# A change to a kernel

A Trainium2 kernel in raw Bass. Each change is traced through the code before it is run; then its result is given, and at the end why.

## The kernel

This version passes the check below. Parts that the changes do not touch are left out, as marked.

~~~python
from contextlib import ExitStack
import concourse.bass as bass
from concourse import mybir
F32 = mybir.dt.float32
BF16 = mybir.dt.bfloat16
F16 = mybir.dt.float16
U32 = mybir.dt.uint32
I32 = mybir.dt.int32
ALU = mybir.AluOpType
ACT = mybir.ActivationFunctionType
AX = mybir.AxisListType
P = 128
D = 128
HID = 512
# ... lines 15 to 17 left out
K = 3
T = 4096
NTT = T // P
NS = NTT // 4
NPH = 4
SEQS = ((0, 1, 2, 3), (4, 5, 6, 7), (0, 1, 2), (3, 4, 5, 6, 7))
AT = tuple(4 * s[0] for s in SEQS)
NT = tuple(4 * len(s) for s in SEQS)
FULL = K * NT[0] + E
NTL = (FULL, K * NTT + E - 1 - FULL) + tuple((K * n * P + E * (P - 1)) // P for n in NT[2:])
NG = tuple((n + 3) // 4 for n in NTL)
TILE0 = tuple(sum(NTL[:n]) for n in range(NPH))
GROUP0 = tuple(sum(NG[:n]) for n in range(NPH))
MT, ML = max(NT), max(NTL)
HS = 3
FRONT = (HS, 3, 2, 3)
GA = tuple(-((E * (P - 1) - (K * (AT[1] * (n == 1) + 4 * f) - FULL * (n == 1)) * P) // P) // 4 for n, f in enumerate(FRONT))
NA = tuple(4 * g for g in GA)
MID = NA[1] + K * (AT[1] + 4) + E - FULL
GM = -((E * (P - 1) - K * NT[0] * P) // P) // 4
NM = 4 * GM
# ... lines 39 to 45 stand in the diff
NW = 3
NXL = 3
NYS = 4
# ... lines 49 to 55 left out
TILES = [(n, k) for n in range(NPH) for k in range(NTL[n])]
GROUPS = [(n, g) for n in range(NPH) for g in range(NG[n])]
NI = len(TILES)
NSC = 8
def size(n, g):
    return min(4, NTL[n] - 4 * g)
# ... lines 62 to 118 left out
TABLES_B = [("V", "Z0", 0), ("A", "Z", 1), ("V", "Z1", 1), ("V", "Z2", 2), ("V", "Z2'", 3), ("V", "Z3", 3), ("V", "Y0", 4), ("V", "Y1", 5),
            ("V", "Y2", 6), ("V", "Y3", 7)]
# ... lines 121 to 126 stand in the diff
    def put(engines, i, kind, s, p):
        for x in engines:
# ... lines 129 to 135 left out
    for s in range(NS):
        for engines, kind, at in CHAIN:
            put(engines, TILE0[1] + at[s], kind, s, 1)
# ... lines 139 to 208 left out
def ring():
    used, last = {}, {}
    free, now, n = [0] * 4, -1, 0
    def take(step, count):
        nonlocal n
        for u in range(count):
            b = min(range(4), key=lambda x: (free[x], (x - n) % 4))
            used.setdefault(step, []).append((4 + b, last.get(b)))
            last[b] = (step, u)
            free[b] = emptied(now, step, u) + 1
# ... lines 219 to 224 stand in the diff
            if next_group(i) is not None:
                take(("X", next_group(i), 0), 1)
# ... lines 227 to 229 left out
USED, LAST = ring()
AIR = 6
def pool_dmas():
# ... lines 233 to 244 left out
    for kind, s in POOL:
        n, q = listed(s, 1 if kind == "K" else 0)
# ... lines 247 to 253 stand in the diff
        j["k", x] = len(j)
    return j
NTH = pool_dmas()
BY_PE = ((3, 0, 4), (5, 0, 4), (7, 0, 2))
class Tick:
    def __init__(self, sem):
        self.sem, self.n = sem, 0
    def on(self, i):
        i.then_inc(self.sem, 1)
        self.n += 1
        return self.n
def macaron_kernel(nc, a, out):
    with ExitStack() as ctx:
        def sb(name, shape, dt=F32):
            return ctx.enter_context(nc.sbuf_tensor(name, shape, dt))
        def sem(name):
            return ctx.enter_context(nc.semaphore(name))
        psum = [ctx.enter_context(nc.psum_tensor(f"ps{i}", [P, 512], F32)) for i in range(8)]
# ... lines 272 to 277 left out
        yk = nc.dram_tensor("yk", [K * NT[3] * P, D], F32, kind="Internal").ap()
# ... lines 279 to 282 left out
        X = sb("X", [P, NTT, D])
        XN = sb("XN", [P, NTT, DXW])
# ... lines 285 to 290 left out
        ident = sb("ident", [P, P])
        LT = sb("LT", [P, P], BF16)
        ones = sb("ones", [P, P], BF16)
        ioei, ioe = sb("ioei", [P, EX], I32), sb("ioe", [P, EX])
        capi, cap = sb("capi", [P, EX], I32), sb("cap", [P, EX])
        ioci, ioc = sb("ioci", [P, NTT], I32), sb("ioc", [P, NTT])
# ... lines 297 to 303 stand in the diff
        V, IX, WHO = sb("V", [P, NTT, 8]), sb("IX", [P, NTT, 8], U32), sb("WHO", [P, NTT, K])
        OH16 = sb("OH16", [P, NTT, K, E], BF16)
# ... lines 306 to 326 left out
        gl = sb("gl", [P, 1])
        one = sb("one", [P, EX])
        pad = sb("pad", [P, DXW])
# ... lines 330 to 343 left out
        dV, eV = sb("dV", [P, MT, K]), sb("eV", [P, MT, K])
        sV, rV = sb("sV", [P, MT]), sb("rV", [P, MT])
        WK = sb("WK", [P, NTT, K])
        SX = [None] + [sb(f"SX{n}", [P, K, NT[n]], U32) for n in range(1, NPH)]
        RC = [None, None] + [sb(f"RC{n}", [P, 2, E]) for n in range(2, NPH)]
# ... lines 349 to 357 left out
        EF = [None] + [sb(f"EF{n}", [P, NTL[n]]) for n in range(1, NPH)]
        eB, eD, eW, eR = ([sb(f"{x}{n}", [1, NTL[n]], U32) for n in range(NPH)] for x in ("eB", "eD", "eW", "eR"))
# ... lines 360 to 370 stand in the diff
        TE = [b[:, :].bitcast(F16)[:, 0:4 * K * NA[0]].rearrange("p (t k i) -> p t k i", k=K, i=NA[0])
              for b in tg[0:4] + ag[0:4]]
        s_x = [sem(f"s_x{i}") for i in range(NS)]
        s_wg, s_v, s_bur, s_bor, s_b3, s_wdn, s_bd = (sem(n) for n in (
            "s_wg", "s_v", "s_bur", "s_bor", "s_b3", "s_wdn", "s_bd"))
        s_dv, s_pool = sem("s_dv"), sem("s_pool")
        s_iota, s_id, s_lt, s_cst, s_bp, s_ac, s_but, s_bu, s_wcp = (sem(n) for n in (
            "s_iota", "s_id", "s_lt", "s_cst", "s_bp", "s_ac", "s_but", "s_bu", "s_wcp"))
        s_xn, s_tp, s_te, s_lg, s_m, s_ct, s_sx, s_taba, s_tab, s_dV, s_eV, s_sy, s_ep = (sem(n) for n in (
            "s_xn", "s_tp", "s_te", "s_lg", "s_m", "s_ct", "s_sx", "s_taba", "s_tab", "s_dV", "s_eV", "s_sy", "s_ep"))
        s_l0, s_wc, s_xna, s_xnb, s_xnc, s_m0, s_ct0, s_sl0, s_ck, s_end, s_tab0, s_or, s_os, s_oh, s_ot, s_inv, s_sg = (
            sem(n) for n in ("s_l0", "s_wc", "s_xna", "s_xnb", "s_xnc", "s_m0", "s_ct0", "s_sl0", "s_ck", "s_end", "s_tab0",
                             "s_or", "s_os", "s_oh", "s_ot", "s_inv", "s_sg"))
        s_x1 = [sem(f"s_x1{j}") for j in range(4)]
        s_air = [sem(f"s_air{j}") for j in range(AIR)]
        s_xp0, s_xh0 = sem("s_xp0"), sem("s_xh0")
        s_pad = [None] + [sem(f"s_pad{n}") for n in range(1, NPH)]
        s_wup, s_wt0 = sem("s_wup"), sem("s_wt0")
        s_xl = [sem(f"s_xl{i}") for i in range(NXL)]
        s_xp, s_xh, s_row, s_up, s_h, s_dn, s_Y = (sem(n) for n in (
            "s_xp", "s_xh", "s_row", "s_up", "s_h", "s_dn", "s_Y"))
        s_ys = [sem(f"s_ys{i}") for i in range(NYS)]
        s_cb = [sem(f"s_cb{q}") for q in range(4)]
        s_l1, s_l2, s_n1, s_t1, s_e1, s_g2, s_i2, s_a2, s_c1, s_du, s_c2, s_t3, s_l3, s_n3 = (sem(n) for n in (
            "s_l1", "s_l2", "s_n1", "s_t1", "s_e1", "s_g2", "s_i2", "s_a2", "s_c1", "s_du", "s_c2", "s_t3", "s_l3", "s_n3"))
        s_t4, s_e4, s_g5, s_i5, s_a5, s_u5, s_wp, s_wt, s_wo, s_wb, s_p7, s_X = (sem(n) for n in (
# ... lines 397 to 402 stand in the diff
        def drained(use):
            (kind, s, p), u = use
            r, c = rank(s, p), s + 1
            if kind == "X":
                n, g = GROUPS[s]
                return (s_xh0, single(n, 4 * g + p) + 1) if 4 * g < singles(n) else (s_xh, s - n - 1)
            return {"T": (s_te, r), "L": (s_m, r), "K": (s_sx, s + 2), "KA": (s_ck, 2), "KB": (s_sl0, 2),
                    "IA": (s_sg, 1), "IB": (s_sg, 2), "KC": (s_sl0, 3), "IC": (s_sg, 3), "A1": (s_e1, c), "A2": ((s_a2, c), (s_c1, 2 * c - 1))[u % 2],
                    "A3": (s_n3, c), "A4": (s_e4, c), "A5": ((s_a5, s_u5)[u % 2], c), "A7": (s_X, c), "W0": (s_wt, 1),
                    "W1": (s_wb, 2), "B": (s_bu, 1), "WC": (s_wc, 2)}[kind]
# ... lines 413 to 416 left out
        def through(j):
            return landings(range(max(0, j - AIR + 1), j + 1))
        def landed(m):
            n, g = GROUPS[m]
            if n == 0:
                return landings([NTH["x", k] for k in range(4 * g, 4 * g + size(n, g))])
            return [(s_xl[m % NXL], 16 * sum(size(*GROUPS[x]) for x in range(NG[0], m + 1)
                                             if x % NXL == m % NXL and GROUPS[x][1]))]
# ... lines 425 to 431 left out
        def scattered(n, count):
            return through(NTH["s", n, 4 * K * count - 1])
# ... lines 434 to 437 left out
        def stored(m):
            n, g = GROUPS[m]
            if n < 3:
                return [(s_ys[m % NYS], 16 * sum(len(homes(*GROUPS[x])) * (2 if GROUPS[x][1] == NG[GROUPS[x][0]] - 1 else 1)
                                                 for x in range(m % NYS, m + 1, NYS)))]
            return landings([NTH["k", k] for k in range(4 * g, 4 * g + size(n, g))])
# ... lines 444 to 449 left out
        def _(e):
            pad_at = {}
            def load_x(q):
                e.dma_start(X[:, 4 * q:4 * q + 4, :], xv[:, 4 * q:4 * q + 4, :]).then_inc(s_x[q], 16)
# ... lines 454 to 462 left out
            for q in SEQS[0]:
# ... lines 464 to 467 left out
            e.dma_start(BD[:], a["ffn_bdown"].rearrange("(o e) d -> o (e d)", o=1).to_broadcast([P, E * D])
                        ).then_inc(s_bd, 16)
            e.wait_ge(s_cst, 1)
            for to, signal in ((xna, s_xna), (xnb, s_xnb), (xnc, s_xnc)):
                e.dma_start(to[ZERO:ZERO + 1, :], pad[0:1, 0:D]).then_inc(signal, 16)
            e.dma_start(xna[NF * P:ZERO, :].rearrange("(t p) d -> p t d", p=P),
# ... lines 474 to 479 stand in the diff
                            XN[:, 4 * s:4 * b, 0:D]).then_inc(signal, 16)
            for q in range(HS):
                e.wait_ge(s_xn, q + 1)
                spread_rows(xna, q, q + 1, s_xna)
            def load_rows(m):
                n, g = GROUPS[m]
                e.wait_ge(*tables_of(n, g))
                at = table(e, eR, n, g, ROWS - P)
                if g == 0:
                    for w in scattered(n, FRONT[n]):
# ... lines 490 to 494 left out
                e.wait_ge(s_xp, m - NXL + 1)
                if n == 3 and g >= NXL:
                    e.wait_ge(s_row, g - NXL + 1)
                for j in range(size(n, g)):
                    e.dma_start(xl[m % NXL][:, j, 0:DX[n]], xs[n][bass.ds(at[j], P), :]
                                ).then_inc(s_xl[m % NXL] if g else s_x1[j], 16)
            def pads(n, x):
# ... lines 502 to 508 left out
                for j in (0, 1):
                    e.dma_start(xs[n][bass.ds(pad_at[2 * (x % 2) + j], P), :], pad[:, 0:DX[n]]).then_inc(s_pad[n], 16)
# ... lines 511 to 514 left out
            def store_y(m):
                n, g = GROUPS[m]
                e.wait_ge(s_Y, TILE0[n] + 4 * g + size(n, g))
                for to, at in homes(n, g):
                    e.dma_start(ys[to].rearrange("(j p) d -> p j d", p=P)[:, 4 * at:4 * at + size(n, g), :],
                                Ys[m % NYS][:, 0:size(n, g), :]).then_inc(s_ys[m % NYS], 16)
            def store(g, a=0, b=4):
                e.dma_start(ov[:, 4 * g + a:4 * g + b, :], X[:, 4 * g + a:4 * g + b, :]).then_inc(s_out, 16)
            load_down(4, E)
            for q in SEQS[1]:
                load_x(q)
            for n in vec:
                e.dma_start(vec[n][:], a["attn_" + n].rearrange("(p o) -> p o", o=1)).then_inc(s_v, 16)
# ... lines 528 to 533 stand in the diff
                    spread_rows(xnc, 0, 4, s_xnc)
                if i == 14:
                    e.wait_ge(s_xn, NS)
# ... lines 537 to 546 left out
                m = GROUP0[n] + k // 4
                if n and k % 4 == 0 and k // 4 + 2 < NG[n]:
# ... lines 549 to 551 left out
                if n + 1 < NPH and k in (NTL[n] - 4, NTL[n] - 3):
                    load_rows(GROUP0[n + 1] + k - (NTL[n] - 4))
            def load_y(q):
                src = yk.rearrange("(p t k) d -> p t k d", t=NT[3], k=K)
                e.dma_start(YL[q], src[:, 4 * q:4 * q + 4, :, :]).then_inc(s_fy[q], 16)
# ... lines 557 to 570 stand in the diff
            e.wait_ge(s_fin, 4)
            store(4)
            e.wait_ge(s_fe, 2)
# ... lines 574 to 582 left out
        def _(e):
# ... lines 584 to 603 left out
            def gather_x(k):
# ... lines 605 to 611 left out
                if m >= NXL:
                    e.wait_ge(s_xp, m - NXL + 1)
# ... lines 614 to 619 left out
            def scatter_x(s, p, x):
# ... lines 621 to 627 left out
                e.indirect_dma_start(
                    xs[n], bass.IndirectOffsetOnAxis(SX[n][:, k, t:t + 1], 0), XN[:, AT[n] + t, 0:DX[n]], None).then_inc(s_air[j % AIR], 16)
            def gather_y(n, t, k):
# ... lines 631 to 633 left out
                if k == 0 and (t == 0 or n == 1 and t == 4):
                    done = GROUP0[1] + MID // 4 if n == 1 and t == 0 else GROUP0[n + 1]
                    for m in range(done - NYS, done):
                        for w in stored(m):
# ... lines 638 to 641 left out
                j = NTH["y", n, K * t + k]
                e.wait_ge(*landing(j - AIR))
                e.indirect_dma_start(
                    YG[:, (AT[n] + t) % 16, k, :], None, ys[n][0:(NTL[0] - NM + MID) * P] if n == 1 and t < 4 else ys[n],
# ... lines 646 to 651 stand in the diff
                e.wait_ge(*landing(j - AIR))
                e.indirect_dma_start(
                    yk, bass.IndirectOffsetOnAxis(row[g % NROW][:, k % 4:k % 4 + 1], 0),
                    Ys[(GROUP0[n] + g) % NYS][:, k % 4, :], None,
# ... lines 656 to 661 left out
            for k in range(NTL[0] - AHEAD):
                gather_x(k + AHEAD)
                while done < SCATTERED[k]:
                    scatter_x(SEQS[1][done // (4 * K)], 0, done % (4 * K))
                    done += 1
            while done < K * NT[1]:
                scatter_x(SEQS[1][done // (4 * K)], 0, done % (4 * K))
                done += 1
            for kind, s in POOL:
# ... lines 671 to 673 left out
                else:
                    n, q = listed(s, 0)
                    for t in range(4 * q, 4 * q + 4):
# ... lines 677 to 683 stand in the diff
                scatter_y(x)
        @block.tensor
        def _(e):
            wd_at = {}
            def bank(step, u=0):
                b, before = USED[step][u]
                if before:
                    e.wait_ge(*drained(before))
                return psum[b]
            def turn4(ps, src):
                for j in range(4):
                    i = e.transpose(ps[:, j * P:(j + 1) * P], src[j], ident[:])
                return i
            def side(step):
# ... lines 698 to 700 left out
                if kind == "T":
                    e.wait_ge(*((s_X, c) if p else (s_x[s], 16)))
                    turn4(bank(step), [X[:, 4 * s + j, :] for j in range(4)]).then_inc(s_tp, 1)
                elif kind == "TF":
                    e.wait_ge(s_x[s], 16)
                    turn4(psum[s], [X[:, 4 * s + j, :] for j in range(4)]).then_inc(s_tp, 1)
# ... lines 707 to 710 left out
                elif kind == "B":
                    e.wait_ge(s_bur, 16)
                    e.transpose(bank(step)[:, 0:E * C], bur[:], ident[0:E * C, 0:E * C]).then_inc(s_but, 1)
# ... lines 714 to 720 left out
                elif kind in ("KA", "KB", "KC"):
# ... lines 722 to 728 left out
                    if kind == "KC":
                        e.matmul(ct[:, (t + 1) * E:(t + 2) * E], ones[:], mc[:, :, 4 * FRONT[1] - 1], start=True, stop=True,
                                 skip_group_check=True)
                        e.matmul(ct[:, (t + 2) * E:(t + 3) * E], ones[:], mc[:, :, 3], start=True, stop=True, skip_group_check=True)
                    e.matmul(ct[:, t * E:(t + 1) * E], ones[:], mc[:, :, t - 1], start=True, stop=True,
                             skip_group_check=True).then_inc(s_ct0, 1)
# ... lines 735 to 747 left out
                elif kind == "K":
# ... lines 749 to 754 left out
                    e.matmul(ct[:, 4 * E:5 * E], ones[:], MC[q][:, :, 3], start=True, stop=True,
                             skip_group_check=True).then_inc(s_ct, 1)
# ... lines 757 to 773 left out
                elif kind == "W0":
                    e.wait_ge(s_v, 16 * (len(vec) + len(wat)))
                    e.transpose(bank(step)[:, 0:D], wat["Wfd"][:], ident[:]).then_inc(s_wp, 1)
                elif kind == "W1":
# ... lines 778 to 780 left out
                    e.matmul(wo[0:1, D:2 * D], vec["bfd"][:, 0:1], wat["Wo"][:], start=True, stop=True,
                             skip_group_check=True).then_inc(s_wo, 1)
# ... lines 783 to 793 left out
            def turn_x(m):
                n, g = GROUPS[m]
                ps = bank(("X", m, 0))
                for w in landed(m):
                    e.wait_ge(*w)
                for j in range(size(n, g)):
                    i = e.transpose(ps[:, j * P:(j + 1) * P], xl[m % NXL][:, j, 0:D], ident[:])
                i.then_inc(s_xp, 1)
                e.wait_ge(*tables_of(n, g))
                for j, v in enumerate(table(e, eW, n, g, HID * (E - 1))):
                    wd_at[(m, j)] = v
            def turn_first(n, x):
                m, j = GROUP0[n] + x // 4, x % 4
                ps = bank(("X", m, j))
                e.wait_ge(*(first_landed(n, x)))
                e.transpose(ps[:, 0:P], xl[m % NXL][:, j, 0:D], ident[:]).then_inc(s_xp0 if j < 3 else s_xp, 1)
                if j == 0:
# ... lines 811 to 816 stand in the diff
            def up(i):
                n, k = TILES[i]
                m, j = GROUP0[n] + k // 4, k % 4
# ... lines 820 to 827 left out
            def down(i):
# ... lines 829 to 835 left out
                if u >= 2 and j == 0:
                    e.wait_ge(s_Y, DRAINS[u - 2][-1] + 1)
# ... lines 838 to 853 left out
            for i in range(NI):
# ... lines 855 to 860 left out
                    down(x)
                if next_group(i) is not None:
# ... lines 863 to 876 stand in the diff
            b_at, wu_at = {}, {}
            def weights_at(m):
                n, g = GROUPS[m]
# ... lines 880 to 882 left out
            def weight(i):
                n, k = TILES[i]
                if i >= NW:
                    e.wait_ge(s_up, i - NW + 1)
                e.activation(WT[i % NW][:], WU[:, :, bass.ds(wu_at.pop((GROUP0[n] + k // 4, k % 4)), D)], ACT.Copy
                             ).then_inc(s_wt0, 1)
            def side(step):
# ... lines 890 to 892 left out
                ps = [psum[b] for b, _ in USED.get(step, [])]
                if kind == "B":
                    e.wait_ge(s_but, 1)
                    e.activation(BU[:], ps[0][:, 0:E * C], ACT.Copy).then_inc(s_bu, 1)
                elif kind == "TF":
                    e.wait_ge(s_tp, s + 1)
                    e.activation(sT[q][:], psum[s][:], ACT.Copy).then_inc(s_te, 1)
                elif kind == "T":
                    e.wait_ge(s_tp, r)
                    e.activation(sT[q][:], ps[0][:], ACT.Copy).then_inc(s_te, 1)
# ... lines 903 to 910 left out
                elif kind == "N":
                    if p == 0:
                        e.wait_ge(s_l0, 1 if s < HS else 2 if s in SEQS[0] else 3)
# ... lines 914 to 919 left out
                elif kind == "A1":
                    e.wait_ge(s_t1, c)
                    e.activation(sT[q][:], ps[0][:], ACT.Copy).then_inc(s_e1, 1)
                elif kind in ("A2", "A5"):
# ... lines 924 to 927 left out
                    e.activation(ag[q][:], ps[0][:], ACT.Identity, bias=whole[:, 0:1]).then_inc(
                        s_a2 if kind == "A2" else s_a5, 1)
                elif kind == "C2":
                    e.wait_ge(s_c1, 2 * c)
                    e.activation(ag[q][:], tg[q][:], ACT.Copy, scale=cD[:, 0:1]).then_inc(s_du, 1)
# ... lines 933 to 943 left out
                elif kind == "W0":
                    e.wait_ge(s_wp, 1)
                    e.activation(wfdT[:], ps[0][:, 0:D], ACT.Copy).then_inc(s_wt, 1)
                elif kind == "W1":
                    e.wait_ge(s_wo, 1)
                    e.wait_ge(s_wb, 1)
                    e.activation(wfo[:], ps[0][:, 0:D], ACT.Copy, scale=0.5).then_inc(s_wb, 1)
                elif kind == "KA":
                    e.wait_ge(s_sl0, 1)
                    e.activation(CT[:, 0:NF, :].rearrange("p t e -> p (t e)"), ps[0][:, 0:NF * E], ACT.Copy).then_inc(s_ck, 1)
                    e.activation(c3[:], ps[0][:, NF * E:(NF + 1) * E], ACT.Copy).then_inc(s_ck, 1)
                elif kind == "RS":
                    for t in range(NSC):
                        e.wait_ge(s_or, t // 2 + 1)
                        e.activation(PO[:, t, :, :], PO[:, t, :, :], ACT.Copy, scale=tok[:, t:t + 1]).then_inc(s_os, 1)
                elif kind == "GL":
                    e.activation(gl[:], gl[:], ACT.Gelu)
                elif kind == "Z":
                    n = s
                    e.wait_ge(s_dV, n + 1)
                    e.activation(eV[:, 0:NT[n]], dV[:, 0:NT[n]], ACT.Exp).then_inc(s_eV, 1)
                    e.activation(gl[:], gl[:], ACT.Gelu)
            def turn_x(m):
# ... lines 967 to 974 left out
                e.activation(xT[m % 2][:, 0:w], psum[USED[("X", m, 0)][0][0]][:, 0:w], ACT.Copy).then_inc(s_xh, 1)
            def turned_over(m):
                n, g = GROUPS[m]
                e.wait_ge(s_up, TILE0[n] + 4 * g + size(n, g))
            def turn_first(n, x):
# ... lines 980 to 987 left out
                e.activation(xT[m % 2][:, j * P:(j + 1) * P], psum[USED[("X", m, j)][0][0]][:, 0:P], ACT.Copy
                             ).then_inc(s_xh0, 1)
            def gelu(i):
                n, k = TILES[i]
                b = b_at.pop((GROUP0[n] + k // 4, k % 4))
                e.wait_ge(s_up, i + 1)
                if i >= 3:
                    e.wait_ge(s_dn, i - 2)
                for c in range(C):
# ... lines 997 to 1002 stand in the diff
                side(step)
            e.wait_ge(s_bu, 1)
# ... lines 1005 to 1008 left out
            for i in range(NI):
                n, k = TILES[i]
# ... lines 1011 to 1017 left out
                if k < 2 and n:
                    m = GROUP0[n] - 1
                    g, last = NG[n - 1] - 1, size(n - 1, NG[n - 1] - 1) - 1
                    a, b = (0, last) if k == 0 else (last, last + 1)
                    e.wait_ge(s_Y, TILE0[n] - 1 + k)
                    for to, at in homes(n - 1, g):
                        e.dma_start(ys[to].rearrange("(j p) d -> p j d", p=P)[:, 4 * at + a:4 * at + b, :],
                                    Ys[m % NYS][:, a:b, :]).then_inc(s_ys[m % NYS], 16)
                if weights_next(i) is not None:
                    weights_at(weights_next(i))
                if i + NW < NI:
                    weight(i + NW)
                if next_group(i) is not None:
# ... lines 1031 to 1036 stand in the diff
                for k in range(K):
                    for j in range(a0, b0):
                        y = YL[s - 3][:, j, k, :]
                        i = e.activation(y, y, ACT.Copy, scale=WK[:, 4 * s + j, k:k + 1])
                    i.then_inc(s_fs, 1)
# ... lines 1042 to 1048 stand in the diff
            summed(0)
            weighted(2)
            summed(1)
            summed(2)
        @block.vector
        def _(e):
# ... lines 1055 to 1113 left out
            def side(step):
                kind, s, p = step
                q, r, c = s % NR, rank(s, p), s + 1
                ps = [psum[b] for b, _ in USED.get(step, [])]
# ... lines 1118 to 1130 left out
                elif kind == "L":
                    lg = ps[0]
                    v, ix = V[:, 4 * s:4 * s + 4, :], IX[:, 4 * s:4 * s + 4, :]
# ... lines 1134 to 1138 left out
                    for j in range(4):
                        i = e.max_index(ix[:, j, :], v[:, j, :], lg[:, j * E:(j + 1) * E])
                    dv.on(i)
                    e.wait_ge(s_dv, dv.n)
                    dv.on(e.tensor_tensor(
                        OH[:, q], ix[:, :, 0:K].rearrange("p t (k o) -> p k t o", o=1).to_broadcast([P, K, 4, E]),
                        ioe[:, 0:E].rearrange("p (a o e) -> p a o e", a=1, o=1).to_broadcast([P, K, 4, E]), ALU.is_equal))
# ... lines 1146 to 1148 left out
                    dv.on(e.tensor_tensor(M[q][:].rearrange("p e t -> p t e"), M01[:], OH[:, q, 2], ALU.add))
                    e.wait_ge(s_dv, dv.n)
# ... lines 1151 to 1157 stand in the diff
                    before = RC[n][:, (x - 1) % 2, :] if x else cap[:, 0:E]
                    e.wait_ge(s_ct, c)
                    dv.on(e.tensor_tensor(
                        SL2[:], ct[:, 0:4 * E].rearrange("p (t e) -> p t e", e=E),
                        before.rearrange("p (o e) -> p o e", o=1).to_broadcast([P, 4, E]), ALU.add))
                    dv.on(e.tensor_tensor(RC[n][:, x % 2, :], ct[:, 4 * E:5 * E], before, ALU.add))
                    e.wait_ge(s_dv, dv.n - 1)
                    dv.on(e.tensor_tensor(
                        tk[:, :, :, :].rearrange("p k t e -> p k (t e)"),
                        OH[:, q].rearrange("p k t e -> p k (t e)"),
                        SL2[:, :, :].rearrange("p t e -> p (t e)").rearrange("p (o n) -> p o n", o=1).to_broadcast(
# ... lines 1169 to 1206 left out
                elif kind == "A7":
                    e.wait_ge(s_p7, c)
                    x4 = X[:, 4 * s:4 * s + 4, :]
                    e.tensor_tensor(x4, x4, ps[0][:, :].rearrange("p (t d) -> p t d", d=D), ALU.add).then_inc(s_X, 1)
                elif kind == "W1":
                    e.wait_ge(s_bor, 16)
                    e.wait_ge(s_wo, 1)
                    e.tensor_tensor(bor[0][:], bor[0][:], ps[0][0:1, D:2 * D], ALU.add).then_inc(s_wb, 1)
# ... lines 1215 to 1439 left out
            def tile_hot(q, a, b):
                e.tensor_tensor(
                    TE[q][:, :, :, 0:b - a].rearrange("p t k i -> p (t k) i"),
                    iotp[:, a:b].rearrange("p (o i) -> p o i", o=1).to_broadcast([P, 4 * K, b - a]),
                    TF[:, 4 * q:4 * q + 4].rearrange("p t k -> p (t k)").rearrange("p (n o) -> p n o", o=1).to_broadcast(
                        [P, 4 * K, b - a]), ALU.is_equal).then_inc(s_ot, 1)
            def row_pair(t):
                e.tensor_tensor(
                    PO[:, t:t + 2, :, :].rearrange("p t k r -> p (t k) r"),
                    iop[:].rearrange("p (o r) -> p o r", o=1).to_broadcast([P, 2 * K, P]),
                    PF[:, t:t + 2].rearrange("p t k -> p (t k)").rearrange("p (n o) -> p n o", o=1).to_broadcast(
                        [P, 2 * K, P]), ALU.is_equal).then_inc(s_or, 1)
# ... lines 1452 to 1462 left out
            def first_table(ends, a, b, then=None):
# ... lines 1464 to 1482 left out
                e.tensor_scalar(eW[0][:, a:b], eip[:, a:b], float(HID), None, ALU.mult).then_inc(s_tab0, 1)
            def first():
                e.wait_ge(s_wcp, 1)
                e.tensor_tensor(wgc[:], wgate[:], psum[USED[("WC", 0, 0)][0][0]][:, 0:E], ALU.subtract).then_inc(s_wc, 1)
# ... lines 1487 to 1798 left out
            def weights(n):
                a, t = AT[n], NT[n]
                e.wait_ge(s_eV, n + 1)
                dv.on(e.tensor_reduce(sV[:, 0:t], eV[:, 0:t], AX.X, ALU.add))
                e.wait_ge(s_dv, dv.n)
                dv.on(e.reciprocal(rV[:, 0:t], sV[:, 0:t]))
                e.wait_ge(s_dv, dv.n)
                dv.on(e.scalar_tensor_tensor(
                    WK[:, a:a + t], eV[:, 0:t], 0.5, rV[:, 0:t].rearrange("p (t o) -> p t o", o=1).to_broadcast([P, t, K]),
                    ALU.mult, ALU.mult))
            def turn_x(m):
                n, g = GROUPS[m]
                k = size(n, g)
                e.wait_ge(*tables_of(n, g))
                for j, v in enumerate(table(e, eD, n, g, D * (E - 1))):
                    bd_at[(m, j)] = v
# ... lines 1815 to 1821 stand in the diff
                    else:
                        for j in range(4):
                            e.wait_ge(*first_landed(n, j))
                    dv.on(e.tensor_tensor(
                        eq[:, 0:k, :], xl[m % NXL][:, 0:k, D + 1:D + K],
                        EF[n][:, 4 * g:4 * g + k].rearrange("p (j o) -> p j o", o=1).to_broadcast([P, k, 2]), ALU.is_equal))
# ... lines 1828 to 1830 left out
                    if g >= NROW:
                        for w in stored(m - NROW):
# ... lines 1833 to 1838 stand in the diff
                j = i - DRAINS[u][0]
                if j == 0:
                    e.wait_ge(s_dn, DRAINS[u][-1] + 1)
                m = GROUP0[n] + k // 4
                if k % 4 == 0 and m >= NYS:
                    for w in stored(m - NYS):
                        e.wait_ge(*w)
                e.tensor_tensor(Ys[m % NYS][:, k % 4, :], YB[u % 2][:, j * D:(j + 1) * D], BD[:, bass.ds(bd_at.pop((m, k % 4)), D)],
                                ALU.add).then_inc(s_Y, 1)
# ... lines 1848 to 1861 left out
            dv.on(e.memset(pad[:], 0.0))
            e.wait_ge(s_dv, dv.n)
# ... lines 1864 to 1869 stand in the diff
            e.tensor_copy(ioc[:], ioci[:])
            e.tensor_copy(iop[:], iopi[:])
            e.tensor_copy(iotp[:], iotpi[:])
# ... lines 1873 to 1879 left out
            for i in range(NI):
# ... lines 1881 to 1886 left out
                if TILES[i] == (3, 1):
                    rows(GROUP0[3])
                elif TILES[i][0] == 3 and next_group(i) is not None:
# ... lines 1890 to 1904 stand in the diff
                            dv.on(i)
            last(4, 0, 4)
# ... lines 1907 to 1927 left out
~~~

## The check

Each version is built for the chip and then run in the instruction-level simulator with its race detector on. The run must end, and the outputs must be finite and agree with the reference within bounds. A version can fail by a data race, a semaphore race, a deadlock, NaN or inf, wrong values, a read of memory that it has not written, or a refusal by the build. The simulator fills memory that was never written with NaN and refuses most reads of bytes that still belong to an earlier tile. The race detector takes semaphore waits and drains, with what follows from them, as order. Queue order serves between TensorE's matmuls and transposes, except in the row-tile case below; on another engine it does not order a compute instruction's write after an earlier compute instruction's read, whatever the distance. It also counts as data races, when nothing orders them, two engines on one PSUM bank and 32-partition quadrant, reads included; two matmuls from different row tiles of one tiling mode into one bank and quadrant; and two Pool instructions in which different Q7 cores both read or both write the same 16 partitions, the cores being counted from each operand's start partition. A wait on an engine's compute instruction covers its earlier compute instructions. Most reads of SBUF or PSUM bytes last written under another tensor's name are refused, padding included.

## Change 1, to the kernel above

~~~diff
--- before.py
+++ after.py
@@ -39,7 +39,7 @@
 NF, NB = 4 * HS, NT[0] - 4 * HS
 CAP = MT * P + P
 ROWS = E * CAP + P
-DXW = D + 4
+DXW = D + 5
 DX = (D, D, D, DXW)
 YROWS = (NTL[0] * P, (NTL[0] - NM + NTL[1]) * P, NTL[2] * P)
 OUTSIDE = 1.0e5
@@ -121,6 +121,12 @@
 TABLES_AT = {2: (TILE0[1] + 38, TILE0[1] + 44), 3: (TILE0[1] + 87, TILE0[1] + 99)}
 FETCHED = tuple(min(K * NT[2], 12 + k // 2) for k in range(NTL[3]))
 LEFT = (K * (NT[3] - 4) * P + E * (P - 1)) // P
+BACK = 4 * ((LEFT + 3) // 4)
+NBK = NTL[3] - BACK
+NOH = 7
+SHARES_AT = BACK + 3
+OH_AT = {x: SHARES_AT + 1 + (0 if x < 3 else 1 if x < 5 else 2 if x < 7 else min(x - 4, NTL[3] - SHARES_AT - 2)) for x in range(NBK)}
+BACK_AT = {x: BACK + 6 + x // 2 if x < 6 else BACK + 3 + x for x in range(NBK)}
 FINAL_AT = tuple(12 + 2 * t if t < 4 else next(k + 13 for k in range(NTL[3]) if FETCHED[k] >= K * (t + 1)) for t in range(NT[2]))
 def schedule():
     slots = {x: {i: [] for i in range(-1, NI)} for x in "PAVS"}
@@ -219,6 +225,8 @@
             n = b + 1
     for i in range(-1, NI):
         now = i
+        if i == TILE0[3] + BACK + 1:
+            free[3] = 2 * NI
         if i >= 0:
             for n0, j in firsts(i)[0] + firsts(i)[1]:
                 take(("X", GROUP0[n0] + j // 4, j % 4), 1)
@@ -247,7 +255,7 @@
         for x in range(4 * K * q, 4 * K * (q + 1)):
             j["s" if kind == "K" else "y", n, x] = len(j)
     got = 0
-    for x in range(NTL[3]):
+    for x in range(BACK):
         while got < FETCHED[x]:
             j["y", 2, got] = len(j)
             got += 1
@@ -297,7 +305,8 @@
         iotli, iotl = sb("iotli", [P, ML], I32), sb("iotl", [P, ML])
         toki, ytki = sb("toki", [P, NTT], I32), sb("ytki", [P, NT[3]], I32)
         iopi, iop = wfo[:, :].bitcast(I32), sb("iop", [P, P], F16)
-        iotpi, iotp = sb("iotpi", [P, NTL[0]], I32), sb("iotp", [P, NTL[0]], F16)
+        hT = [sb(f"hT{i}", [P, HID]) for i in range(3)]
+        iotpi, iotp = hT[2][:, 0:NTL[0]].bitcast(I32), sb("iotp", [P, NTL[0]], F16)
         tok = sb("tok", [P, NTT])
         st6, mv = sb("st6", [P, NTT, 6]), sb("mv", [P, NTT, 2])
         v1, nr, na, nb = (sb(n, [P, NTT]) for n in ("v1", "nr", "na", "nb"))
@@ -360,11 +369,15 @@
         eP = [None] + [sb(f"eP{n}", [1, E], U32) for n in range(1, NPH)]
         xl = [sb(f"xl{i}", [P, 4, DXW]) for i in range(NXL)]
         xT = [sb(f"xT{i}", [P, 512]) for i in range(2)]
-        hT = [sb(f"hT{i}", [P, HID]) for i in range(3)]
         Ys = [sb(f"Ys{i}", [P, 4, D]) for i in range(NYS)]
         eq, dk = sb("eq", [P, 4, 2]), sb("dk", [P, 4])
         row = [sb(f"row{i}", [P, 4], U32) for i in range(NROW)]
+        share = sb("share", [P, NBK])
         YG = sb("YG", [P, 16, K, D])
+        spare = XN[:, :, :].rearrange("p t d -> p (t d)")
+        at_token, HOT = spare[:, 0:512], [spare[:, 512 * (x + 1):512 * (x + 2)] for x in range(NOH)]
+        eN, eH = (b[:, :, :].rearrange("p t k -> p (t k)")[:, 0:2 * NBK].rearrange("p (t k) -> p t k", k=2) for b in (dV, eV))
+        one3, sum3 = sV[:, 0:NBK], rV[:, 0:NBK]
         WY = WD[:, :, :].rearrange("p e n -> p (e n)").rearrange("p (t k d) -> p t k d", k=K, d=D)
         YL = [YG[:, 12:16]] + [YG[:, 4 * q:4 * q + 4] for q in range(3)] + [WY[:, 0:4]]
         PO = YG[:, :, :, :].rearrange("p t k d -> p (t k d)").bitcast(F16).rearrange("p (t k r) -> p t k r", k=K, r=P)
@@ -397,6 +410,7 @@
             "s_t4", "s_e4", "s_g5", "s_i5", "s_a5", "s_u5", "s_wp", "s_wt", "s_wo", "s_wb", "s_p7", "s_X"))
         s_fin, s_out, s_fs, s_fp, s_fe = (sem(n) for n in ("s_fin", "s_out", "s_fs", "s_fp", "s_fe"))
         s_fy = [sem(f"s_fy{q}") for q in range(5)]
+        s_exp, s_hot, s_back, s_ykz = (sem(n) for n in ("s_exp", "s_hot", "s_back", "s_ykz"))
         xv = a["x"].rearrange("b s d -> (b s) d").rearrange("(t p) d -> p t d", p=P)
         ov = out.rearrange("b s d -> (b s) d").rearrange("(t p) d -> p t d", p=P)
         WDf = WD[:, :, :].rearrange("p e n -> p (e n)")
@@ -474,6 +488,11 @@
                         pad[:, 0:D].rearrange("p (o d) -> p o d", o=1).to_broadcast([P, ZERO // P - NF, D])).then_inc(s_xna, 16)
             for n in range(1, NPH):
                 e.dma_start(xs[n][E * CAP:ROWS, :], pad[:, 0:DX[n]]).then_inc(s_pad[n], 16)
+            def empty_seq7():
+                dst = yk.rearrange("(p t k) d -> p t k d", t=NT[3], k=K)
+                for t in range(NT[3] - 4, NT[3]):
+                    e.dma_start(dst[:, t, :, :], pad[:, 0:D].rearrange("p (o d) -> p o d", o=1).to_broadcast([P, K, D])
+                                ).then_inc(s_ykz, 16)
             def spread_rows(to, s, b, signal):
                 at = 4 * P * s + (1 if s >= 4 else 0)
                 e.dma_start(to[at:at + 4 * P * (b - s), :].rearrange("(t p) d -> p t d", p=P),
@@ -528,6 +547,8 @@
             for n in wat:
                 e.dma_start(wat[n][:], a["attn_" + n]).then_inc(s_v, 16)
             for i, (n, k) in enumerate(TILES):
+                if i == 20:
+                    empty_seq7()
                 if i == 4:
                     e.wait_ge(s_xn, 4)
                     spread_rows(xnb, 0, 4, s_xnb)
@@ -557,14 +578,11 @@
             e.wait_ge(s_fin, 3)
             store(2)
             e.wait_ge(s_cb[3], 2)
-            for w in through(NTH["k", LEFT - 1]):
+            for w in through(NTH["k", BACK - 1]):
                 e.wait_ge(*w)
             for q in range(4):
                 load_y(q)
             e.wait_ge(s_dn, NI)
-            for m in range(len(GROUPS) - NYS, len(GROUPS)):
-                for w in stored(m):
-                    e.wait_ge(*w)
             load_y(4)
             e.wait_ge(s_fe, 1)
             store(3)
@@ -646,6 +664,8 @@
                     bass.IndirectOffsetOnAxis(SY[n][:, t // 4, k, t % 4:t % 4 + 1], 0)).then_inc(s_air[j % AIR], 16)
             def scatter_y(k):
                 n, g = 3, k // 4
+                if k == 0:
+                    e.wait_ge(s_ykz, 64)
                 e.wait_ge(s_Y, TILE0[n] + k + 1)
                 e.wait_ge(s_row, g + 1)
                 j = NTH["k", k]
@@ -677,7 +697,7 @@
                         for k in range(K):
                             gather_y(n, t, k)
             got = 0
-            for x in range(NTL[3]):
+            for x in range(BACK):
                 while got < FETCHED[x]:
                     gather_y(2, got // K, got % K)
                     got += 1
@@ -811,6 +831,17 @@
                     e.wait_ge(*tables_of(n, 0))
                     for y, v in enumerate(table(e, eW, n, x // 4, HID * (E - 1))):
                         wd_at[(m, y)] = v
+            def give_back(x):
+                m, j = GROUP0[3] + (BACK + x) // 4, (BACK + x) % 4
+                if x == 0:
+                    e.wait_ge(*drained(LAST[3]))
+                    e.matmul(psum[7][:], ident[:], X[:, 28:32, :].rearrange("p t d -> p (t d)"), start=True, stop=True)
+                e.wait_ge(s_hot, x + 1)
+                e.wait_ge(s_Y, TILE0[3] + BACK + x + 1)
+                for t in range(4):
+                    i = e.matmul(psum[7][:, t * P:(t + 1) * P], HOT[x % NOH][:, t * P:(t + 1) * P], Ys[m % NYS][:, j, :],
+                                 start=False, stop=True, skip_group_check=True)
+                i.then_inc(s_back, 1)
             def warm(count):
                 for _ in range(count):
                     e.transpose(HB[0][:, 0:P], ident[:], ident[:])
@@ -863,14 +894,21 @@
                     turn_x(next_group(i))
                 for step in SLOTS["P"][i]:
                     side(step)
+                for x in range(NBK):
+                    if i == TILE0[3] + BACK_AT[x]:
+                        give_back(x)
+            for x in range(NBK):
+                if BACK_AT[x] >= NTL[3]:
+                    give_back(x)
             for x, (s, a0, b0) in enumerate(BY_PE):
-                ps = psum[4 + x][:, 0:(b0 - a0) * D]
-                e.wait_ge(*drained(LAST[x]))
-                e.matmul(ps, ident[:], X[:, 4 * s + a0:4 * s + b0, :].rearrange("p t d -> p (t d)"), start=True, stop=False)
+                ps = psum[7 if s == 7 else 4 + x][:, 0:(b0 - a0) * D]
+                if s < 7:
+                    e.wait_ge(*drained(LAST[x]))
+                    e.matmul(ps, ident[:], X[:, 4 * s + a0:4 * s + b0, :].rearrange("p t d -> p (t d)"), start=True, stop=False)
                 for k in range(K):
                     e.wait_ge(s_fs, K * x + k + 1)
                     i = e.matmul(ps.rearrange("p (t d) -> p t d", d=D), ident[:], YL[s - 3][:, a0:b0, k, :],
-                                 start=False, stop=(k == K - 1))
+                                 start=False, stop=(s == 7 or k == K - 1), skip_group_check=(s == 7))
                 i.then_inc(s_fp, 1)
         @block.scalar
         def _(e):
@@ -997,6 +1035,15 @@
                     x = e.activation(hT[i % 3][:, c * P:(c + 1) * P], HB[i % 2][:, c * P:(c + 1) * P], ACT.Gelu,
                                      bias=BU[:, bass.ds(b + c, 1)])
                 x.then_inc(s_h, 1)
+            def shares():
+                e.wait_ge(s_eV, NPH)
+                for g in range(BACK // 4, NG[3]):
+                    m, k = GROUP0[3] + g, size(3, g)
+                    for w in landed(m):
+                        e.wait_ge(*w)
+                    i = e.activation(eN[:, 4 * g - BACK:4 * g - BACK + k, :], xl[m % NXL][:, 0:k, D:D + 4:3], ACT.Exp)
+                i.then_inc(s_exp, 1)
+                e.activation(gl[:], gl[:], ACT.Gelu)
             for q in (1, 3):
                 e.dma_start(X[:, 4 * q:4 * q + 4, :], xv[:, 4 * q:4 * q + 4, :]).then_inc(s_x[q], 16)
             for step in SLOTS["A"][-1]:
@@ -1031,6 +1078,8 @@
                     turn_x(next_group(i))
                 for step in SLOTS["A"][i]:
                     side(step)
+                if TILES[i] == (3, SHARES_AT):
+                    shares()
             def weighted(x):
                 s, a0, b0 = BY_PE[x]
                 e.wait_ge(s_fy[s - 3], 16)
@@ -1042,7 +1091,7 @@
             def summed(x):
                 s, a0, b0 = BY_PE[x]
                 e.wait_ge(s_fp, x + 1)
-                e.activation(X[:, 4 * s + a0:4 * s + b0, :].rearrange("p t d -> p (t d)"), psum[4 + x][:, 0:(b0 - a0) * D],
+                e.activation(X[:, 4 * s + a0:4 * s + b0, :].rearrange("p t d -> p (t d)"), psum[7 if s == 7 else 4 + x][:, 0:(b0 - a0) * D],
                              ACT.Copy).then_inc(s_fe, 1)
             weighted(0)
             weighted(1)
@@ -1151,7 +1200,13 @@
                     e.tensor_tensor_scan(MC[q][:].rearrange("p e t -> p (e t)"), run4[:].rearrange("p e t -> p (e t)"),
                                          M[q][:].rearrange("p e t -> p (e t)"), 0.0, ALU.mult, ALU.add).then_inc(s_m, 1)
                     if s in SEQS[3]:
-                        e.tensor_copy(XN[:, 4 * s:4 * s + 4, D:D + K], ix[:, :, 0:K])
+                        e.tensor_copy(XN[:, 4 * s:4 * s + 4, D + (s == 7):D + K], ix[:, :, (s == 7):K])
+                    if s == 7:
+                        far = XN[:, 4 * s:4 * s + 4, D:D + 4:3]
+                        dv.on(e.tensor_tensor(far, v[:, :, 1:K], v[:, :, 0:1].to_broadcast([P, 4, 2]), ALU.subtract))
+                        e.wait_ge(s_dv, dv.n)
+                        dv.on(e.tensor_tensor(
+                            far, far, nr[:, 4 * s:4 * s + 4].rearrange("p (t o) -> p t o", o=1).to_broadcast([P, 4, 2]), ALU.mult))
                 elif kind == "K":
                     ct = ps[0]
                     n, x = listed(s, p)
@@ -1815,7 +1870,7 @@
             def rows(m):
                 n, g = GROUPS[m]
                 k = size(n, g)
-                if n == 3:
+                if n == 3 and g < BACK // 4:
                     if g:
                         for w in landed(m):
                             e.wait_ge(*w)
@@ -1833,6 +1888,40 @@
                             e.wait_ge(*w)
                     e.tensor_tensor(row[g % NROW][:, 0:k], dk[:, 0:k], xl[m % NXL][:, 0:k, DXW - 1], ALU.add
                                     ).then_inc(s_row, 1)
+            def tokens_of():
+                for w in scattered(3, len(SEQS[3])):
+                    e.wait_ge(*w)
+                for t in range(4):
+                    i = e.tensor_scalar(at_token[:, t * P:(t + 1) * P], iop[:], float(K * NT[3]), float(K * (NT[3] - 4 + t)),
+                                        ALU.mult, ALU.add)
+                    dv.on(i)
+            def shares():
+                e.wait_ge(s_exp, 1)
+                for g in range(BACK // 4, NG[3]):
+                    m, k, a0 = GROUP0[3] + g, size(3, g), 4 * g - BACK
+                    dv.on(e.tensor_tensor(
+                        eH[:, a0:a0 + k, :], xl[m % NXL][:, 0:k, D + 1:D + K],
+                        EF[3][:, 4 * g:4 * g + k].rearrange("p (j o) -> p j o", o=1).to_broadcast([P, k, 2]), ALU.is_equal))
+                dv.on(e.scalar_tensor_tensor(sum3, eN[:, :, 0], 1.0, eN[:, :, 1], ALU.add, ALU.add))
+                e.wait_ge(s_dv, dv.n)
+                dv.on(e.scalar_tensor_tensor(one3, eH[:, :, 0], -1.0, eH[:, :, 1], ALU.add, ALU.add))
+                e.wait_ge(s_dv, dv.n)
+                dv.on(e.tensor_tensor(eH[:, :, 0], eH[:, :, 0], eN[:, :, 0], ALU.mult))
+                dv.on(e.tensor_tensor(eH[:, :, 1], eH[:, :, 1], eN[:, :, 1], ALU.mult))
+                dv.on(e.reciprocal(sum3, sum3))
+                e.wait_ge(s_dv, dv.n - 1)
+                dv.on(e.tensor_tensor(eH[:, :, 0], eH[:, :, 0], eH[:, :, 1], ALU.add))
+                e.wait_ge(s_dv, dv.n)
+                dv.on(e.tensor_tensor(one3, eH[:, :, 0], one3, ALU.subtract))
+                e.wait_ge(s_dv, dv.n)
+                dv.on(e.scalar_tensor_tensor(share[:], one3, 0.5, sum3, ALU.mult, ALU.mult))
+                e.wait_ge(s_dv, dv.n)
+            def hot(x):
+                m, j = GROUP0[3] + (BACK + x) // 4, (BACK + x) % 4
+                if x >= NOH:
+                    e.wait_ge(s_back, x - NOH + 1)
+                e.tensor_scalar(HOT[x % NOH], at_token, xl[m % NXL][:, j, DXW - 1:DXW], share[:, x:x + 1],
+                                ALU.is_equal, ALU.mult).then_inc(s_hot, 1)
             def bias_down(i):
                 n, k = TILES[i]
                 u = DRAIN_OF[i]
@@ -1864,6 +1953,7 @@
             e.memset(pad[:, DXW - 1:DXW], OUTSIDE).then_inc(s_cst, 1)
             e.wait_ge(s_iota, 1)
             e.tensor_copy(XN[:, AT[3]:AT[3] + NT[3], DXW - 1], ytki[:])
+            e.memset(XN[:, AT[3]:AT[3] + NT[3], D + K:D + K + 1], 0.0)
             e.tensor_copy(ioe[:], ioei[:])
             e.tensor_copy(cap[:], capi[:])
             e.tensor_scalar(capt[:], capi[:, 0:E], 1.0 / P, None, ALU.mult)
@@ -1890,15 +1980,25 @@
                     rows(next_group(i))
                 for step in SLOTS["V"][i]:
                     side(step)
+                if TILES[i] == (3, 40):
+                    tokens_of()
+                if TILES[i] == (3, SHARES_AT + 1):
+                    shares()
+                for x in range(NBK):
+                    if TILES[i] == (3, OH_AT[x]):
+                        hot(x)
             def last(s, a, b):
                 y = YL[s - 3]
                 e.wait_ge(s_fy[s - 3], 16)
+                if s == 7:
+                    e.wait_ge(s_back, NBK)
                 for k in range(K):
                     for j in range(a, b):
                         if k:
                             e.wait_ge(s_dv, dv.n - (b - a - 1))
+                        x = psum[7][:, j * D:(j + 1) * D] if s == 7 and k == 0 else X[:, 4 * s + j, :]
                         i = e.scalar_tensor_tensor(X[:, 4 * s + j, :], y[:, j, k, :], WK[:, 4 * s + j, k:k + 1],
-                                                   X[:, 4 * s + j, :], ALU.mult, ALU.add)
+                                                   x, ALU.mult, ALU.add)
                         if k == K - 1 and j == b - 1:
                             i.then_inc(s_fin, 1)
                         else:
~~~

### Trace

1. The diff, by its main hunks.
   - DXW goes from D+4 to D+5, so XN, xl, pad and xs[3] rows grow.
   - New constants BACK, NBK, NOH, SHARES_AT, OH_AT, BACK_AT.
   - ring(): bank 7 (index 3) is retired after tile BACK+1 of phase 3.
   - pool_dmas and the Pool loop stop at BACK.
   - iotpi becomes a view of hT[2].
   - share is added; at_token and HOT are views of XN; eN, eH, one3, sum3 are views of dV, eV, sV, rV.
   - Four semaphores are added: s_exp, s_hot, s_back, s_ykz.
   - SP zero-fills the sequence-7 part of yk; the waits before load_y change.
   - scatter_y waits on s_ykz.
   - PE gains give_back into psum[7], and the final sum of sequence 7 moves from bank 6 to bank 7.
   - Scalar gains shares(); summed reads bank 7.
   - "L" stores different extra columns for s == 7; rows stops at BACK.
   - Vector gains tokens_of, shares, hot; last(7, ...) reads psum[7] at k == 0.

2. Numbers. E is not printed; taking E = 8 as an illustration: FULL = 56, NTL = (56, 47, 43, 67), NG[3] = 17. LEFT = 7160 // 128 = 55, BACK = 56, NBK = 11, SHARES_AT = 59. OH_AT = 60, 60, 60, 61, 61, 62, 62, 63, 64, 65, 66. BACK_AT = 62, 62, 63, 63, 64, 64, 65, 66, 67, 68, 69, the last three after the loop. FETCHED reaches 36 at x = 48, below 56, so all phase-2 gathers are still issued.

3. Space. XN +128 bytes, xl +48, pad +4, share +44, and iotpi's own 224 bytes are gone. Net growth is nil. The XN view needs 512 * 8 = 4096 floats of 32 * 133 = 4256. It fits.

4. Are XN's old readers finished when at_token is written? tokens_of waits `scattered(3, len(SEQS[3]))`, the last x scatter, and Pool's chain `landing(j - AIR)` covers earlier ones. HOT slots sit in the same range and come later. This closes there.

5. Are eN and eH safe over dV and eV? Scalar waits `e.wait_ge(s_eV, NPH)`, its own last read of dV. Vector's weights(3) read of eV carries a dv tick, but its call site is in left-out lines; nothing printed contradicts an intervening s_dv wait. Width is 22 of 60 floats.

6. Share arithmetic. `far` takes columns D and D+3 and holds two scaled logit differences; eN is their exp. With slot 1 matching: eH0 = 1, one3 = 0, numerator e1. With no match: one3 = -1, numerator 0 + 1 = 1. Share = numerator * 0.5 / (1 + e1 + e2), the same form as WK. In-place steps are separated by dv waits; `dv.n - 1` reaches the second multiply. Pad rows carry 1e5 in the last column, outside at_token's values up to 7677.

7. xl lifetime. Groups 14, 15, 16 occupy three distinct slots. Loading group 16 requires s_row >= 14, and rows for g = 0..13 give exactly 14. No later load overwrites them. Scalar waits landed(m), and Vector follows through s_exp.

8. Ys and removed waits. The stored() block before load_y(4) named scatters that no longer exist. Scatters 0..55 are covered by through(NTH["k", BACK-1]); bias_down for group 16 needs stored group 12 only. Ys slots of groups 14..16 are never reused. The zero fill makes 4 * 16 = 64 on s_ykz before any scatter.

9. Can give_back and hot block each other? hot(7) at tile 63 needs s_back 1, given by PE at tile 62, which needs s_hot 1 (tile 60) and Y of tile 56. hot(10) at 66 needs give_back(3), PE tile 63, Y of tile 59. give_back(5) at PE tile 64 needs Y of tile 61. Whether that Y is ready depends on DRAINS, left out; a cycle is possible but not shown.

10. Bank 7 before the final phase. The ring excludes index 3 after tile 57, and give_back(0) waits drained(LAST[3]). `start=True` over 512 columns sets the whole bank; the later `start=False` matmuls accumulate, as the Trainium skill's PSUM page describes. The one-hot orientation is rows by tokens, so the product is token by D.

11. Bank 7 in the final phase. BY_PE's third entry is (7, 0, 2). PE runs `ps = psum[7 if s == 7 else 4 + x][:, 0:(b0 - a0) * D]`, columns 0..255, after `e.wait_ge(s_fs, K * x + k + 1)`, values 7, 8, 9. Those increments come from Scalar's weighted(2), which waits only s_fy[4].

12. Vector's last(7, ...) has to cover j = 2, 3, the tiles PE does not take. Its k = 0 operand is `psum[7][:, j * D:(j + 1) * D]`, columns 256..511 of the same 2 KiB bank, all four quadrants. Its waits are s_fy[4] >= 16 and s_back >= 11.

13. Is the Vector read ordered before or after PE's three matmuls? s_back 11 fires before them on PE, so it does not order them after the read. PE waits s_fs, which neither follows Vector's last nor is signalled by it. Vector in the printed body waits neither s_fp nor s_fe. Both sides become free at the same s_fy[4]. Disjoint columns do not help: the Trainium skill's page on PSUM says collisions go by bank and quadrant.

14. Is there a second pair? summed(2) on Scalar reads psum[7] columns 0..255 after s_fp 3. It is likewise unordered with Vector's read of 256..511; reads against reads count. Before the change, sequence 7 on Vector added from X in SBUF and PE's partial sat in bank 6, so no such meeting existed.

15. The calls of last for sequence 7 are left out, but the new `if s == 7` branches in last imply one, and these lines are unchanged by the diff, written when no PSUM was read there. A wait on s_fp or s_fe would have had no purpose then.

16. Weighing. The unordered bank-7 accesses by Vector against PE and Scalar follow from printed waits and exist on every schedule. The DRAINS cycle is only possible. The forecast is a data race on PSUM bank 7 at the end of the kernel.

Verdict before the run: it fails with a data race (chance of passing: 13 in 100).

### Result

The version failed with a data race.

~~~text
PsumBankConflict: PSUM bank conflict (core 0): PE WRITE(ps7) and the earlier DVE READ(ps7) both use PSUM bank 7, partitions 0-31, and nothing orders them: the earlier instruction is DVE instruction #1739 and engine PE is only synchronized with DVE instructions through #1713.
Prior Instruction I-27311 : DVE TensorScalarPtr out=[dt.float32@X_set+3968:[[4096, 128], [1, 128]]] in=[dt.float32@WD_set+1152:[[6144, 128], [1, 128]], dt.float32@WK_set+93:[[96, 128], [1, 1]], dt.float32@ps7_set+384:[[512, 128], [1, 128]]] op0=AluOpType.mult reverse0=False op1=AluOpType.add reverse1=False apply_transpose=False is_tensor_scalar_addr=False is_scalar_tensor_tensor=True is_tensor_tensor_scan=False negate_second_output=False  update:S[s_dv]++1
Current Instruction I-13346 :  PE Matmult wait:S[s_fs]>=7 out=[dt.float32@ps7_set:[[512, 128], [1, 256]]] in=[dt.float32@WD_set:[[6144, 128], [384, 2], [1, 128]], dt.float32@ident_set:[[128, 128], [1, 128]]] start_tensor_calc=False stop_tensor_calc=True tile_size=(128, 128) tile_position=(0, 0) 
~~~

## Trying a fix

Step 13 found this fault: ps7+384 is `last`'s k = 0 read for j = 3, and `s_fs`>=7 opens PE's third `BY_PE` entry. Waiting for `s_fe` 3 orders Vector behind that write and also behind Scalar's read from step 14.

~~~diff
--- before.py
+++ after.py
@@ -1993,4 +1993,5 @@
                 if s == 7:
                     e.wait_ge(s_back, NBK)
+                    e.wait_ge(s_fe, 3)
                 for k in range(K):
                     for j in range(a, b):
~~~

`summed(2)` signals the third `s_fe` after reading bank 7 and waits for `s_fp` 3, so Vector's read follows both accesses. PE and Scalar need `s_fy[4]`, whose load SP issues before its own `s_fe` waits, so no printed cycle arises. No tile is added. The left-out calls of `last` and a value or ordering fault in the new one-hot path, hidden so far, are the remaining risks. Chance of passing: 77 in 100.

The patched version passed the check.

The passing run confirms that the wait for `s_fe` 3 ends the reported conflict; the patched version was not run on a chip. It cures the fault, since Vector's sum for sequence 7 now follows the last read of bank 7 by Scalar. It gives up the overlap of that sum with PE's and Scalar's work on the other half. The kept wait for `s_back` is now implied. No other printed place needs mending.

## Why change 1 failed

A PSUM bank and quadrant may be used by one engine at a time, reads included and whatever the columns; the rule comes from the check and from the Trainium skill's PSUM page. Before the change Vector's addend for sequence 7 lay in SBUF, so Vector had no part in any PSUM bank there.

A chip would meet the same fault if the accesses overlap in time. That page gives `PSUM_COLLISION`, status 1004 and wrong read data for it (not run).

The trace in hindsight. The forecast was right. Step 13 decided it: nothing orders Vector's read and PE's matmuls.

- **Steps 1 and 10:** "after tile BACK+1" and "after tile 57" are false. `free[3] = 2 * NI` is set before that tile's takes, so retirement starts at tile BACK+1 itself.
- **Step 13:** "Both sides become free at the same s_fy[4]" is false. PE needs `s_fs` 7, which Scalar gives after `summed(0)` and its scaling. Vector needs `s_fy[4]` and `s_back` 11.
- **Step 2:** E = 8, taken there as an illustration, is not the kernel's value. The message gives WD rows of 6144 values, which is 12 experts of 512, and a row of 8 * 512 = 4096 could not be split into `(t k d)` with K * D = 384. With E = 12, NTL is (60, 47, 47, 71), BACK is 60 and NBK is still 11. The tile and group numbers in steps 2 and 7 to 10 that rest on BACK = 56 are off, while their arguments keep their form.
- **Step 3:** iotpi had 240 bytes, so the net change is a saving of 16 bytes.
- **Step 8:** the removed `stored()` block also named the last group that is still scattered, which `through(NTH["k", BACK - 1])` covers.

Step 4 tested only the scatters, not the DMA reads of XN in `spread_rows`. Steps 5, 9 and 15 leaned on left-out lines. The message confirms step 15 for j = 3. The patched version keeps the lines doubted in steps 4, 5 and 9, which settles them in the simulator. Step 14's pair with `summed(2)` follows from the printed waits, but no run reported it; the patched version orders it too.

To carry over. When different engines use one PSUM bank and 32-partition quadrant, even in disjoint columns, check that waits, or what follows from them, order every cross-engine pair there, reads included. A common earlier wait does not order them against each other.
